# Per-group loading of the input rows, and the layer 1 and layer 2 parameter loads moved from the scalar queue to the sync queue

A Trainium2 kernel in raw Bass, reviewed for correctness before it was run.

## The reference

~~~python
import numpy as np
import jax
import jax.numpy as jnp
def _softmax(x, axis=-1):
    return jax.nn.softmax(x, axis=axis)
def _gelu(x):
    return jax.nn.gelu(x, approximate=True)
def _silu(x):
    return jax.nn.silu(x)
def _sigmoid(x):
    return jax.nn.sigmoid(x)
def _layernorm(x, axis=-1, eps=1e-05):
    m = jnp.mean(x, axis=axis, keepdims=True)
    v = jnp.var(x, axis=axis, keepdims=True)
    return (x - m) / jnp.sqrt(v + eps)
def _scatter_add(tgt, idx, src, axis=0):
    return tgt.at[idx].add(src)
def _segment_sum(src, seg, n):
    return jax.ops.segment_sum(src, seg, n)
kernel_name = 'mk_adj_preln_d4_adj_r2_4ffe2e'
def setup_inputs(seed: int=0):
    np.random.seed(seed)
    _w = jnp.asarray
    def _rec_inputs():
        import jax
        import jax.numpy as jnp
        _gk = jax.random.key(seed)
        x = 7.22e-05 + 1 * jax.random.normal(jax.random.fold_in(_gk, 1), (1354, 256), jnp.float32)
        _a = jax.random.bernoulli(jax.random.fold_in(_gk, 2), 0.0118168, (1354, 1354))
        _a = jnp.logical_or(_a, jnp.swapaxes(_a, -1, -2))
        _a = jnp.logical_or(_a, jnp.eye(1354, dtype=bool))
        _af = _a.astype(jnp.float32)
        _af = _af * jax.random.uniform(jax.random.fold_in(_gk, 3), (1354, 1354), jnp.float32, 0.05, 1)
        adj = _af
        return (x, adj)
    x, adj = _rec_inputs()
    def _L0_gnn_setup():
        import jax, jax.numpy as jnp
        import numpy as np
        N = 8192
        IN_F = 256
        OUT_F = 256
        key = jax.random.key(seed)
        k1, k2, k3, k4, k5 = jax.random.split(key, 5)
        stdv = 1.0 / np.sqrt(OUT_F)
        inp = {'input': jax.random.normal(k1, (N, IN_F), dtype=jnp.float32), 'adj': jax.random.uniform(k2, (N, N), dtype=jnp.float32), 'weight': jax.random.uniform(k3, (IN_F, OUT_F), dtype=jnp.float32, minval=-stdv, maxval=stdv), 'learnable_diag_1': 0.01 * jax.random.normal(k4, (IN_F,), dtype=jnp.float32), 'bias': jax.random.uniform(k5, (OUT_F,), dtype=jnp.float32, minval=-stdv, maxval=stdv)}
        return inp
    _L0_gnn_all = _L0_gnn_setup()
    _L0_gnn_in = {k: v for k, v in _L0_gnn_all.items() if k in ('weight', 'learnable_diag_1', 'bias')}
    del _L0_gnn_all
    def _L1_gnn_setup():
        import jax, jax.numpy as jnp
        import numpy as np
        N = 3072
        D_IN = 256
        D_OUT = 256
        DENSITY = 0.005
        key = jax.random.key(seed)
        ks = jax.random.split(key, 12)
        x = jax.random.normal(ks[0], (N, D_IN), dtype=jnp.float32)
        adj_a = (jax.random.uniform(ks[1], (N, N)) < DENSITY).astype(jnp.float32)
        adj_b = (jax.random.uniform(ks[2], (N, N)) < DENSITY).astype(jnp.float32)
        W_sa = jax.random.normal(ks[3], (D_IN, D_OUT), dtype=jnp.float32) * (1.414 / np.sqrt(D_IN + D_OUT))
        a_sa = jax.random.normal(ks[4], (1, 2 * D_OUT), dtype=jnp.float32) * (1.414 / np.sqrt(1 + 2 * D_OUT))
        stdv = 1.0 / np.sqrt(D_OUT)
        W_gcnb = jax.random.uniform(ks[5], (D_IN, D_OUT), minval=-stdv, maxval=stdv, dtype=jnp.float32)
        b_gcnb = jax.random.uniform(ks[6], (D_OUT,), minval=-stdv, maxval=stdv, dtype=jnp.float32)
        s = 1.0 / np.sqrt(2 * D_IN)
        Wa = jax.random.uniform(ks[7], (1, 2 * D_IN), minval=-s, maxval=s, dtype=jnp.float32)
        ba = jax.random.uniform(ks[8], (1,), minval=-s, maxval=s, dtype=jnp.float32)
        Wb = jax.random.uniform(ks[9], (1, 2 * D_IN), minval=-s, maxval=s, dtype=jnp.float32)
        bb = jax.random.uniform(ks[10], (1,), minval=-s, maxval=s, dtype=jnp.float32)
        return {'x': x, 'adj_a': adj_a, 'adj_b': adj_b, 'W_sa': W_sa, 'a_sa': a_sa, 'W_gcnb': W_gcnb, 'b_gcnb': b_gcnb, 'Wa': Wa, 'ba': ba, 'Wb': Wb, 'bb': bb}
    _L1_gnn_all = _L1_gnn_setup()
    _L1_gnn_in = {k: v for k, v in _L1_gnn_all.items() if k in ('W_sa', 'a_sa', 'W_gcnb', 'b_gcnb', 'Wa', 'ba', 'Wb', 'bb')}
    del _L1_gnn_all
    def _L2_gnn_setup():
        import jax, jax.numpy as jnp
        import numpy as np
        N, D_IN, D_ATTN, STEPS, P_NUC, TAU = (2048, 256, 64, 2, 0.9, 1.0)
        LN_EPS = 1e-05
        def _xavier(key, shape):
            fan_in, fan_out = (shape[-2], shape[-1])
            lim = np.sqrt(6.0 / (fan_in + fan_out))
            return jax.random.uniform(key, shape, jnp.float32, -lim, lim)
        def _adj_from_feats(Xa, W1, W2, W3):
            Q = Xa @ W1
            K = Xa @ W3
            logits = Q @ W2 @ K.T / TAU
            idx = jnp.argsort(-logits, axis=1)
            vals = jnp.take_along_axis(logits, idx, axis=1)
            csum = jnp.cumsum(jax.nn.softmax(vals, axis=1), axis=1)
            k_i = jnp.sum(csum < P_NUC, axis=1) + 1
            ranks = jnp.arange(logits.shape[1])[None, :]
            keep_sorted = ranks < k_i[:, None]
            inv = jnp.argsort(idx, axis=1)
            keep = jnp.take_along_axis(keep_sorted, inv, axis=1)
            masked = jnp.where(keep, logits, -jnp.inf)
            return jax.nn.softmax(masked, axis=1)
        key = jax.random.key(seed)
        ks = jax.random.split(key, 9)
        return {'X': jax.random.normal(ks[0], (N, D_IN), jnp.float32), 'S': jax.random.uniform(ks[1], (N, N), jnp.float32), 'W1': _xavier(ks[2], (D_IN, D_ATTN)), 'W2': _xavier(ks[3], (D_ATTN, D_ATTN)), 'W3': _xavier(ks[4], (D_IN, D_ATTN)), 'U1': _xavier(ks[5], (STEPS, D_IN, D_IN)), 'U2': _xavier(ks[6], (STEPS, D_IN, D_IN)), 'U3': _xavier(ks[7], (STEPS, D_IN, D_IN)), 'gamma': jnp.ones((D_IN,), jnp.float32), 'beta': jnp.zeros((D_IN,), jnp.float32)}
    _L2_gnn_all = _L2_gnn_setup()
    _L2_gnn_in = {k: v for k, v in _L2_gnn_all.items() if k in ('W1', 'W2', 'W3', 'U1', 'U2', 'U3', 'gamma', 'beta')}
    del _L2_gnn_all
    def _L3_gnn_setup():
        import jax, jax.numpy as jnp
        import numpy as np
        N = 4096
        D_IN = 256
        D_OUT = 256
        key = jax.random.key(seed)
        k1, k2, k3, k4 = jax.random.split(key, 4)
        x = jax.random.normal(k1, (N, D_IN), dtype=jnp.float32)
        adj = jax.random.uniform(k2, (N, N), dtype=jnp.float32)
        bound = 1.0 / np.sqrt(D_IN)
        W = jax.random.uniform(k3, (D_OUT, D_IN), minval=-bound, maxval=bound, dtype=jnp.float32)
        b = jax.random.uniform(k4, (D_OUT,), minval=-bound, maxval=bound, dtype=jnp.float32)
        return {'x': x, 'adj': adj, 'W': W, 'b': b}
    _L3_gnn_all = _L3_gnn_setup()
    _L3_gnn_in = {k: v for k, v in _L3_gnn_all.items() if k in ('W', 'b')}
    del _L3_gnn_all
    return {'x': x, 'adj': adj, 'L0_gnn_weight': _L0_gnn_in['weight'], 'L0_gnn_learnable_diag_1': _L0_gnn_in['learnable_diag_1'], 'L0_gnn_bias': _L0_gnn_in['bias'], 'L1_gnn_W_sa': _L1_gnn_in['W_sa'], 'L1_gnn_a_sa': _L1_gnn_in['a_sa'], 'L1_gnn_W_gcnb': _L1_gnn_in['W_gcnb'], 'L1_gnn_b_gcnb': _L1_gnn_in['b_gcnb'], 'L1_gnn_Wa': _L1_gnn_in['Wa'], 'L1_gnn_ba': _L1_gnn_in['ba'], 'L1_gnn_Wb': _L1_gnn_in['Wb'], 'L1_gnn_bb': _L1_gnn_in['bb'], 'L2_gnn_W1': _L2_gnn_in['W1'], 'L2_gnn_W2': _L2_gnn_in['W2'], 'L2_gnn_W3': _L2_gnn_in['W3'], 'L2_gnn_U1': _L2_gnn_in['U1'], 'L2_gnn_U2': _L2_gnn_in['U2'], 'L2_gnn_U3': _L2_gnn_in['U3'], 'L2_gnn_gamma': _L2_gnn_in['gamma'], 'L2_gnn_beta': _L2_gnn_in['beta'], 'L3_gnn_W': _L3_gnn_in['W'], 'L3_gnn_b': _L3_gnn_in['b']}
def reference(x, adj, L0_gnn_weight, L0_gnn_learnable_diag_1, L0_gnn_bias, L1_gnn_W_sa, L1_gnn_a_sa, L1_gnn_W_gcnb, L1_gnn_b_gcnb, L1_gnn_Wa, L1_gnn_ba, L1_gnn_Wb, L1_gnn_bb, L2_gnn_W1, L2_gnn_W2, L2_gnn_W3, L2_gnn_U1, L2_gnn_U2, L2_gnn_U3, L2_gnn_gamma, L2_gnn_beta, L3_gnn_W, L3_gnn_b):
    import jax
    import jax.numpy as jnp
    def _L0_gnn_ref(input, adj, weight, learnable_diag_1, bias):
        import jax, jax.numpy as jnp
        import numpy as np
        N = 8192
        IN_F = 256
        OUT_F = 256
        e1 = jnp.matmul(adj, input)
        e2 = e1 * (learnable_diag_1 + 1.0)
        return jnp.matmul(input - e2, weight) + bias
    def _L1_gnn_ref(x, adj_a, adj_b, W_sa, a_sa, W_gcnb, b_gcnb, Wa, ba, Wb, bb):
        import jax, jax.numpy as jnp
        import numpy as np
        N = 3072
        D_IN = 256
        D_OUT = 256
        DENSITY = 0.005
        type_sum_a = adj_a @ x
        type_sum_b = adj_b @ x
        attn_a = jax.nn.sigmoid(jnp.concatenate([type_sum_a, x], axis=1) @ Wa.T + ba)
        attn_b = jax.nn.sigmoid(jnp.concatenate([type_sum_b, x], axis=1) @ Wb.T + bb)
        h = x @ W_sa
        Hd = h.shape[1]
        s_left = h @ a_sa[0, :Hd]
        s_right = h @ a_sa[0, Hd:]
        scores = s_left[:, None] + s_right[None, :]
        e = jnp.where(adj_a != 0, jnp.exp(-jax.nn.leaky_relu(scores, 0.01)), 0.0)
        attn = e / (jnp.sum(e, axis=1, keepdims=True) + 1e-05)
        x_a = attn @ h
        x_b = adj_b @ (x @ W_gcnb) + b_gcnb
        return jax.nn.sigmoid(attn_a * x_a + attn_b * x_b)
    def _L2_gnn_ref(X, S, W1, W2, W3, U1, U2, U3, gamma, beta):
        import jax, jax.numpy as jnp
        import numpy as np
        N, D_IN, D_ATTN, STEPS, P_NUC, TAU = (2048, 256, 64, 2, 0.9, 1.0)
        LN_EPS = 1e-05
        def _xavier(key, shape):
            fan_in, fan_out = (shape[-2], shape[-1])
            lim = np.sqrt(6.0 / (fan_in + fan_out))
            return jax.random.uniform(key, shape, jnp.float32, -lim, lim)
        def _adj_from_feats(Xa, W1, W2, W3):
            Q = Xa @ W1
            K = Xa @ W3
            logits = Q @ W2 @ K.T / TAU
            idx = jnp.argsort(-logits, axis=1)
            vals = jnp.take_along_axis(logits, idx, axis=1)
            csum = jnp.cumsum(jax.nn.softmax(vals, axis=1), axis=1)
            k_i = jnp.sum(csum < P_NUC, axis=1) + 1
            ranks = jnp.arange(logits.shape[1])[None, :]
            keep_sorted = ranks < k_i[:, None]
            inv = jnp.argsort(idx, axis=1)
            keep = jnp.take_along_axis(keep_sorted, inv, axis=1)
            masked = jnp.where(keep, logits, -jnp.inf)
            return jax.nn.softmax(masked, axis=1)
        n = X.shape[0]
        S = S + jnp.eye(n, dtype=X.dtype)
        Rf = S / jnp.clip(S.sum(axis=1, keepdims=True), 1e-12)
        Rb = S / jnp.clip(S.sum(axis=0), 1e-12)[:, None]
        Xf, Xb, Xa = (X, X, X)
        Z = jnp.zeros_like(X)
        for s in range(STEPS):
            A = _adj_from_feats(Xa, W1, W2, W3)
            Xf = Rf @ Xf
            Xb = Rb @ Xb
            Xa = A @ Xa
            Z = Z + (Xf @ U1[s] + Xb @ U2[s] + Xa @ U3[s])
        Y = X + Z
        mu = Y.mean(axis=-1, keepdims=True)
        var = Y.var(axis=-1, keepdims=True)
        return (Y - mu) / jnp.sqrt(var + LN_EPS) * gamma + beta
    def _L3_gnn_ref(x, adj, W, b):
        import jax, jax.numpy as jnp
        import numpy as np
        N = 4096
        D_IN = 256
        D_OUT = 256
        a = adj + jnp.eye(adj.shape[0], dtype=adj.dtype)
        d = jnp.sum(a, axis=1) ** (-0.5)
        a_norm = d[:, None] * a * d[None, :]
        support = a_norm @ x
        out = support @ W.T + b
        out = jax.nn.relu(out)
        return out
    h = jnp.maximum(_layernorm(x, axis=-1), 0.0)
    x = x + _L0_gnn_ref(h, adj, L0_gnn_weight, L0_gnn_learnable_diag_1, L0_gnn_bias)
    h = jnp.maximum(_layernorm(x, axis=-1), 0.0)
    x = x + _L1_gnn_ref(h, adj, adj, L1_gnn_W_sa, L1_gnn_a_sa, L1_gnn_W_gcnb, L1_gnn_b_gcnb, L1_gnn_Wa, L1_gnn_ba, L1_gnn_Wb, L1_gnn_bb)
    h = jnp.maximum(_layernorm(x, axis=-1), 0.0)
    x = x + _L2_gnn_ref(h, adj, L2_gnn_W1, L2_gnn_W2, L2_gnn_W3, L2_gnn_U1, L2_gnn_U2, L2_gnn_U3, L2_gnn_gamma, L2_gnn_beta)
    h = jnp.maximum(_layernorm(x, axis=-1), 0.0)
    x = x + _L3_gnn_ref(h, adj, L3_gnn_W, L3_gnn_b)
    return x
_drawn_inputs = setup_inputs
def setup_inputs(seed=0):
    import zlib
    import numpy as np
    out = dict(_drawn_inputs(seed))
    spreads = {'L2_gnn_gamma': (1.0, 0.2), 'L2_gnn_beta': (0.0, 0.341)}
    factors = {'L0_gnn_learnable_diag_1': 5.873,
     'L0_gnn_bias': 6.399,
     'L1_gnn_W_sa': 3.304,
     'L1_gnn_a_sa': 36.99,
     'L1_gnn_b_gcnb': 60.547,
     'L1_gnn_Wa': 64.0,
     'L1_gnn_Wb': 64.0,
     'L2_gnn_W1': 3.868,
     'L3_gnn_b': 8.0}
    for name, (base, spread) in spreads.items():
        noise = np.random.default_rng([zlib.crc32(name.encode()), seed]).standard_normal(out[name].shape)
        drawn = base * np.exp(spread * noise) if base else spread * noise
        out[name] = jnp.asarray(drawn.astype(out[name].dtype))
    for name, factor in factors.items():
        out[name] = (out[name] * factor).astype(out[name].dtype)
    return out
~~~

## The kernel before

This version passed the check below.

Parts that the change does not touch are left out, as marked.

~~~python
from contextlib import ExitStack
import numpy as np
import concourse.bass as bass
from concourse import mybir
P = 128
ALU = mybir.AluOpType
ACT = mybir.ActivationFunctionType
F32 = mybir.dt.float32
F32R = mybir.dt.float32r
BF16 = mybir.dt.bfloat16
F16 = mybir.dt.float16
I32 = mybir.dt.int32
U32 = mybir.dt.uint32
AX_X = mybir.AxisListType.X
BANK = 512
LN_EPS = 1e-5
SOFT_EPS = 1e-5
SLOPE = 0.01
P_NUC = 0.9
STEPS = 2
PAIRS = (1, 6)
MORE_PAIRS = 2
GU_PROBES = range(0, 3)
SFB_PROBES = range(3, 13)
GU_EARLY = 6
SHARED = 4
BELOW = 1.0 - 2.0 ** -24
FULL_PROBES = 40
FIRST_PROBE = 12.0
AHEAD = 6.0
CLIP_LO, CLIP_HI = 0.04, 0.9
HUGE = 1e30
def gnn_stack(nc, x, adj, w0, diag1, bias0, w_sa, a_sa, w_gcnb, b_gcnb, wa, ba, wb, bb,
              w1, w2, w3, u1, u2, u3, gamma, beta, w_l3, b_l3, out):
    N, D = x.shape
    NT = -(-N // P)
    TAIL = N - (NT - 1) * P
    C = D // P
    A = w1.shape[1]
    GROUPS = [range(g, min(g + 4, NT)) for g in range(0, NT, 4)]
    SLICES = [(s, min(BANK, N - s)) for s in range(0, N, BANK)]
    LEAST = (1.0 - P_NUC) / N * 0.999
    def rows(t):
        return P if t < NT - 1 else TAIL
    def width(group):
        return sum(rows(t) for t in group)
    with ExitStack() as ctx:
        def sb(name, shape, dt=F32):
            return ctx.enter_context(nc.sbuf_tensor(name, shape, dt))
        def shared(name, shape, parts_name):
            with nc.sbuf_tensor(name, shape, F32) as plain:
# ... lines 52 to 54 left out
        def sem(name):
            return ctx.enter_context(nc.semaphore(name))
# ... lines 57 to 59 left out
        wide, wide_parts = shared("wide", [P, 5672], "wide_parts")
        xres, scratch_parts = shared("xres", [P, NT, D], "scratch_parts")
        h = sb("h", [P, NT, D])
        y, y_parts = shared("y", [P, NT, D], "y_parts")
        hT = sb("hT", [P, C, N])
        gT, gT_parts = shared("gT", [P, 2 * NT * P], "gT_parts")
        wb1 = sb("wb1", [P, C, 2 * D])
        wb2 = sb("wb2", [P, C, 2 * D + 5])
        rowv = sb("rowv", [P, 3, D])
        part = sb("part", [P, 2, D])
        w13 = sb("w13", [P, C, 3 * A])
        w2s = sb("w2s", [A, 2 * A])
        ident = sb("ident", [P, P])
        ident_parts = sb("ident_parts", [P, P], F32R)
# ... lines 74 to 76 left out
        top8 = sb("top8", [P, 2, NT, 8])
        cols = sb("cols", [P, 16])
        sq32 = sb("sq32", [P, 2, 32])
        flag = sb("flag", [1, 8])
# ... lines 81 to 84 left out
        ps = ctx.enter_context(nc.psum_tensor("ps", [P, 8, BANK], F32))
        psf = ps[:].rearrange("p b n -> p (b n)")
        x2_dram = nc.dram_tensor("x2_rows", (N, D), F32).ap()
        yflat = y[:].rearrange("p t n -> p (t n)")
        v0 = wide[:, 0:NT * (D + 2)].rearrange("p (t n) -> p t n", n=D + 2)
        hh1 = wide[:, NT * (D + 2):NT * (2 * D + 3)].rearrange("p (t n) -> p t n", n=D + 1)
        fb = wide[:, 0:NT * 2 * D].rearrange("p (t n) -> p t n", n=2 * D)
        x3 = wide[:, 0:NT * D].rearrange("p (t n) -> p t n", n=D)
        scratch = xres[:].rearrange("p t n -> p (t n)")
        masked = scratch[:, 0:N]
        dumps = (masked, scratch[:, N:2 * N], gT[:, 0:N])
        qT = scratch[0:A, 0:N]
        other = (waste, scratch[:, N:N + N // 2].bitcast(BF16))
        order = scratch[:, N + N // 2:2 * N].bitcast(F16)
        late = scratch[:, N + N // 2:2 * N].bitcast(BF16)
        left = gT[:, 0:N]
        adj_high = probs_parts[:].rearrange("p (t n) -> p t n", t=NT)
        adj_low = adjT_parts[:].rearrange("p (t n) -> p t n", t=NT)
        v_high = y_parts[:].rearrange("p (t n) -> p t n", t=NT)
        v_low = wide_parts[:, NT * D:2 * NT * D].rearrange("p (t n) -> p t n", t=NT)
        qw_parts = gT_parts[:, 0:N]
        k_high = gT_parts[:, N:2 * N]
        k_low = scratch_parts[:, N:2 * N]
        sxT = yflat.rearrange("p (t c n) -> p t c n", t=NT, c=C)
        pT = gT[:].rearrange("p (s t n) -> p s t n", s=2, t=NT)
        wsaT = yflat[:, 0:C * D].rearrange("p (c n) -> p c n", c=C)
        w_left = yflat[:, C * D:C * D + C * P].rearrange("p (c n) -> p c n", c=C)
        xa_row = part
        wl3 = wb2[:, 1, 0:2 * D].rearrange("p (s n) -> p s n", s=2)
        names = ("mean var std rstd shift rowsum col0 col1 col2 rinv cinv dnode zsum nmax goal least "
                 "lo mhi hi mlo probe mass reached missed s1 s2 w1 w2 f1 f2 tstar allow kept kinv above open dinv "
                 "spred ssum scount tneg nudge").split()
        S = {n: stat[:, i, :] for i, n in enumerate(names)}
        def pair(first):
            return stat[:, names.index(first):names.index(first) + 2, :]
        lo_mhi, hi_mlo, probe_mass, verdicts, chosen, gaps = map(pair, "lo hi probe reached s1 w1".split())
        x_in = sem("x_in")
        adj_in = [sem(f"adj_in{t}") for t in range(NT)]
        l0_in = sem("l0_in")
        l1_in = sem("l1_in")
        l2_in = sem("l2_in")
        u12_in = sem("u12_in")
        u12b_in = sem("u12b_in")
        u3_in = sem("u3_in")
        w3_in = sem("w3_in")
        vec_in = sem("vec_in")
        x2_out = sem("x2_out")
        x2_in = sem("x2_in")
        y_out = sem("y_out")
        ident_ready = sem("ident_ready")
        ones_set = sem("ones_set")
        stats_set = sem("stats_set")
        scale_ready = sem("scale_ready")
        std_ready = sem("std_ready")
        rstd_ready = sem("rstd_ready")
        h_ready = sem("h_ready")
        rows_turned = sem("rows_turned")
        hT_ready = sem("hT_ready")
        adj_turned = sem("adj_turned")
        adjT_ready = sem("adjT_ready")
        wd_ready = sem("wd_ready")
        hw_made = sem("hw_made")
        hw_taken = sem("hw_taken")
        v_made = sem("v_made")
        v_taken = sem("v_taken")
        bias_added = sem("bias_added")
        l0_made = sem("l0_made")
        l0_taken = sem("l0_taken")
        wsa_turned = sem("wsa_turned")
        wsaT_ready = sem("wsaT_ready")
# ... lines 155 to 223 left out
        class Chain:
            def __init__(self, eng, own):
                self.eng, self.own, self.counts, self.base = eng, own, {}, None
            def link(self, ins):
                n = self.counts[self.own] = self.counts.get(self.own, 0) + 1
                ins.then_inc(self.own, 1)
                self.eng.wait_ge(self.own, n if self.base is None else self.base + n)
            def lag(self, ins):
                n = self.counts[self.own] = self.counts.get(self.own, 0) + 1
                ins.then_inc(self.own, 1)
                if n > 1:
                    self.eng.wait_ge(self.own, n - 1 if self.base is None else self.base + (n - 1))
            def tell(self, ins, other):
                n = self.counts[other] = self.counts.get(other, 0) + 1
                ins.then_inc(other, 1)
                self.eng.wait_ge(other, n)
        adj_rows = [adj[t * P:t * P + rows(t), :] for t in range(NT)]
        Q_BANKS, K_BANKS = (0, 1, 6), (2, 3, 7)
        V3_BANKS = (0, 1, 2, 3, 0, 1, 2, 3, 0, 1, 0)
        L3_BANKS = (2, 3, 6, 7, 0, 1, 4, 5)
        def turn_bank(g, c):
            return 4 + 2 * (g % 2) + c
        def out_bank(m):
            return 5 + m % 2
        def row_tiles(dram):
            full = (NT - 1) * P
            return (dram[0:full, :].rearrange("(t p) d -> p t d", p=P), dram[full:N, :])
        def chunks(w):
            return w.rearrange("(c p) n -> p c n", p=P)
        def bcast(v):
            return v.partition_broadcast(P)
        block = ctx.enter_context(nc.Block())
        @block.sync
        def _(sp):
            xm, xt = row_tiles(x)
            sp.dma_start(xres[:, 0:NT - 1, :], xm).then_inc(x_in, 16)
            sp.dma_start(xres[0:TAIL, NT - 1, :], xt).then_inc(x_in, 16)
            for t in range(NT):
                sp.dma_start(probs[0:rows(t), t, :], adj_rows[t]).then_inc(adj_in[t], 16)
            sp.wait_ge(v_taken, NT)
            for k, u in enumerate((u1, u2)):
                sp.dma_start(wb1[:, :, k * D:(k + 1) * D], chunks(u[0])).then_inc(u12_in, 16)
            sp.wait_ge(hh_made, NT)
            for k, u in enumerate((u1, u2)):
                sp.dma_start(wb2[:, :, k * D:(k + 1) * D], chunks(u[1])).then_inc(u12b_in, 16)
            for t in range(NT):
                sp.wait_ge(x2_ready, t + 1)
                sp.dma_start(x2_dram[t * P:t * P + rows(t), :], xres[0:rows(t), t, :]).then_inc(x2_out, 16)
            sp.wait_ge(gu_made, 2 * NT)
            for s in range(STEPS):
                sp.dma_start(wb1[:, :, s * D:(s + 1) * D], chunks(u3[s])).then_inc(u3_in, 16)
            sp.dma_start(wl3, chunks(w_l3)).then_inc(w3_in, 16)
            sp.wait_ge(x2_ready, NT)
            for k, v in enumerate((gamma, beta, b_l3)):
                sp.dma_start(rowv[:, k, :], bcast(v)).then_inc(vec_in, 16)
            sp.wait_ge(sfb_made, NT)
            sp.wait_ge(x2_out, 16 * NT)
            xm, xt = row_tiles(x2_dram)
            sp.dma_start(x3[:, 0:NT - 1, :], xm).then_inc(x2_in, 16)
            sp.dma_start(x3[0:TAIL, NT - 1, :], xt).then_inc(x2_in, 16)
            for t in range(NT):
                sp.wait_ge(out_ready, t + 1)
                sp.dma_start(out[t * P:t * P + rows(t), :], xres[0:rows(t), t, :]).then_inc(y_out, 16)
            sp.wait_ge(y_out, 16 * NT)
        @block.gpsimd
        def _(pool):
            ch = Chain(pool, pool_step)
            ch.link(nc.gpsimd.memset(ident[:], 0.0))
            ch.tell(nc.gpsimd.affine_select(out=ident[:], in_=ident[:], compare_op=ALU.not_equal, fill=1.0,
                                            base=0, pattern=[[-1, P]], channel_multiplier=1), ident_ready)
            ch.tell(nc.gpsimd.memset(v0[:, :, D:D + 1], 1.0), ones_set)
            ch.tell(nc.gpsimd.memset(hh1[:, :, D:D + 1], 1.0), ones_set)
            pool.wait_ge(l0_in, 16 * 3)
            pool.wait_ge(h_ready, NT)
            for t in range(NT):
                r = rows(t)
                ch.tell(nc.gpsimd.tensor_tensor(xres[0:r, t, :], xres[0:r, t, :], rowv[0:r, 0, :], ALU.add),
                        bias_added)
            def add_part(n, t):
# ... lines 303 to 321 left out
            for t in range(NT):
                r = rows(t)
                ch.tell(nc.gpsimd.tensor_tensor(x3[0:r, t, :], x3[0:r, t, :], rowv[0:r, 1, :], ALU.add),
                        x2_biased)
            for t in range(NT):
# ... lines 327 to 331 left out
        def _(pe):
            def bank(b, r, n, at=0):
                return ps[0:r, b, at:at + n]
            def product(dst, pairs):
                for k, (lhsT, rhs) in enumerate(pairs):
                    last = pe.matmul(dst, lhsT, rhs, start=(k == 0), stop=(k == len(pairs) - 1))
                return last
            def turn_rows(k, g):
                group = GROUPS[g]
                pe.wait_ge(h_ready, NT * k + group[-1] + 1)
                if g == 2:
                    pe.wait_ge(hT_ready, 6 * k + 2)
                for c in range(C):
                    for q, t in enumerate(group):
                        r = rows(t)
                        last = pe.transpose(bank(turn_bank(g, c), P, r, q * P), h[0:r, t, c * P:(c + 1) * P],
# ... lines 348 to 352 left out
            pe.wait_ge(ident_ready, 1)
            for g in range(len(GROUPS)):
                turn_rows(0, g)
            pe.wait_ge(wd_ready, 1)
# ... lines 357 to 367 left out
            n = 0
            for group in GROUPS:
                for jt in range(NT):
                    if jt == 0:
                        for t in group:
                            pe.wait_ge(adj_in[t], 16)
                    if n == 2:
                        pe.wait_ge(hw_taken, NT)
                        pe.wait_ge(v_taken, NT)
                    if n >= 8:
                        pe.wait_ge(adjT_ready, n - 7)
                    for q, t in enumerate(group):
                        r = rows(t)
                        last = pe.transpose(bank(ring[n % 8], rows(jt), r, q * P),
# ... lines 382 to 393 left out
            def layer1_rows(tiles):
                for t in tiles:
                    r, b = rows(t), 2 * (t % 2)
                    hs = [hT[:, c, t * P:t * P + r] for c in range(C)]
                    if t >= 2:
                        pe.wait_ge(xg_taken, t - 1)
                    product(bank(b + 1, r, D + 5), [(hs[c], wb2[:, c, D:2 * D + 5]) for c in range(C)]
                            ).then_inc(xg_made, 1)
                    if t >= 2:
                        pe.wait_ge(hh_taken, t - 1)
                    product(bank(b, r, D), [(hs[c], wb2[:, c, 0:D]) for c in range(C)]).then_inc(hh_made, 1)
            for it in range(NT):
                if it >= 4:
                    pe.wait_ge(l0_taken, it - 3)
                product(bank(it % 4, rows(it), D + 1), adj_pairs(it, v0, n=D + 1)).then_inc(l0_made, 1)
                if it == 0:
                    pe.wait_ge(l1_in, 16 * 11)
                    for e in range(C):
                        for c in range(C):
# ... lines 413 to 454 left out
            def logits(step):
                for k, (s, n) in enumerate(SLICES):
                    pe.wait_ge(qk_taken, 9 * step + 2 * k + 1)
                    product(bank(Q_BANKS[k], 2 * A, n), [(w2s[:], qT[:, s:s + n])]).then_inc(qk_made, 1)
                pe.wait_ge(qk_taken, 9 * step + 9)
                for it in range(NT):
# ... lines 461 to 468 left out
            def turn_weights(step, t):
# ... lines 470 to 472 left out
                for g, group in enumerate(GROUPS):
                    job = 3 * m + g
                    if job >= 5:
                        pe.wait_ge(pT_ready, job - 4)
                    for q, jt in enumerate(group):
                        last = pe.transpose(bank(job % 5, rows(jt), r, q * P),
                                            probs[0:r, t, jt * P:jt * P + rows(jt)], ident[0:r, 0:r])
# ... lines 480 to 507 left out
            pe.wait_ge(mix_ready, NT)
            pe.wait_ge(l2_in, 16 * 5)
            turn_rows(2, 1)
            pe.wait_ge(hT_ready, 14)
# ... lines 512 to 518 left out
            for jt in range(NT):
                r = rows(jt)
                for c in range(C):
                    xs = h[0:r, jt, c * P:(c + 1) * P]
                    for k, (s, n) in enumerate(SLICES):
                        pe.matmul(bank(3 * c + k, P, n), xs, adjT[0:r, jt, s:s + n], start=(jt == 0), stop=False)
            for c in range(C):
                for k, (s, n) in enumerate(SLICES):
                    pe.matmul(bank(3 * c + k, P, n), ident[:], hT[:, c, s:s + n],
                              start=False, stop=True).then_inc(sx_made, 1)
            pe.wait_ge(sx_taken, 2 * len(SLICES))
            pe.wait_ge(u12_in, 32)
            pe.wait_ge(u12b_in, 32)
            def sx_times_u(tiles):
                for t in tiles:
                    r = rows(t)
                    for k, w in enumerate((wb1, wb2)):
                        if t >= 2:
                            pe.wait_ge(gu_taken, t - 1)
# ... lines 538 to 542 left out
            pe.wait_ge(xaT_ready, NT)
            for g in range(len(GROUPS)):
                project(g)
            logits(1)
# ... lines 547 to 579 left out
            def layer3_sum(it, jts, first, last):
                r, b = rows(it), L3_BANKS[it % 8]
                pairs = []
                for jt in jts:
                    cut = (slice(0, rows(jt)), jt, slice(it * P, it * P + r))
                    v = (slice(0, rows(jt)), jt)
                    pairs += [(adj_high[cut], v_high[v]), (adj_high[cut], v_low[v]), (adj_low[cut], v_high[v])]
                if last:
                    pairs += [(ident_parts[0:r, 0:r], v_high[0:r, it, :]), (ident_parts[0:r, 0:r], v_low[0:r, it, :])]
                for k, (lhsT, rhs) in enumerate(pairs):
                    ins = pe.matmul(bank(b, r, D), lhsT, rhs, start=(first and k == 0),
                                    stop=(last and k == len(pairs) - 1))
                if last:
                    ins.then_inc(l3_made, 1)
            pe.wait_ge(ax_added, NT - 1)
            turn_rows(3, 0)
            pe.wait_ge(hT_ready, 20)
            layer3_rows(GROUPS[0])
            pe.wait_ge(ax_added, NT)
            turn_rows(3, 1)
            pe.wait_ge(hT_ready, 22)
            layer3_rows(GROUPS[1])
            early = range(0, GROUPS[1][-1] + 1)
            pe.wait_ge(v3_taken, early[-1] + 1)
            pe.wait_ge(ident_split, 1)
            pe.wait_ge(adj_low_ready, early[-1] + 1)
            for it in range(4):
                layer3_sum(it, early, True, False)
            turn_rows(3, 2)
            pe.wait_ge(hT_ready, 24)
            layer3_rows(GROUPS[2])
            pe.wait_ge(v3_taken, NT)
            pe.wait_ge(adj_low_ready, NT)
            for it in range(4):
                layer3_sum(it, GROUPS[2], False, True)
            for it in range(4, NT):
                if it >= 8:
                    pe.wait_ge(l3_taken, it - 7)
                layer3_sum(it, range(NT), True, True)
        @block.scalar
        def _(act):
            ch = Chain(act, act_step)
            act.dma_start(wb1[:, :, 0:D], chunks(w0)).then_inc(l0_in, 16)
            act.dma_start(cols[:, 6:6 + C], diag1.rearrange("(c p) -> p c", p=P)).then_inc(l0_in, 16)
            act.dma_start(rowv[:, 0, :], bcast(bias0)).then_inc(l0_in, 16)
            act.dma_start(wb2[:, :, 0:D], chunks(w_sa)).then_inc(l1_in, 16)
            act.dma_start(wb2[:, :, D:2 * D], chunks(w_gcnb)).then_inc(l1_in, 16)
            for k, w in enumerate((wa, wb)):
                for s in range(2):
                    act.dma_start(wb2[:, :, 2 * D + k + 2 * s],
                                  w[0, s * D:(s + 1) * D].rearrange("(c p) -> p c", p=P)).then_inc(l1_in, 16)
            for s in range(2):
                act.dma_start(cols[:, s:2 * C:2],
                              a_sa[0, s * D:(s + 1) * D].rearrange("(c p) -> p c", p=P)).then_inc(l1_in, 16)
            act.dma_start(rowv[:, 1, :], bcast(b_gcnb)).then_inc(l1_in, 16)
            act.dma_start(cols[:, 8:9], bcast(ba)).then_inc(l1_in, 16)
            act.dma_start(cols[:, 9:10], bcast(bb)).then_inc(l1_in, 16)
            act.dma_start(w13[:, :, 0:A], chunks(w1)).then_inc(l2_in, 16)
            for s in range(2):
                act.dma_start(w13[:, :, (1 + s) * A:(2 + s) * A], chunks(w3)).then_inc(l2_in, 16)
                act.dma_start(w2s[:, s * A:(s + 1) * A], w2).then_inc(l2_in, 16)
            def norm_root(g):
                some = slice(GROUPS[g][0], GROUPS[g][-1] + 1)
                act.wait_ge(scale_ready, ch.counts.get(std_ready, 0) + 1)
                ch.tell(nc.scalar.activation(S["std"][:, some], S["var"][:, some], ACT.Sqrt, bias=cols[:, 10:11]),
                        std_ready)
            def norm_apply(g, dst, src, func, done, free=None):
                act.wait_ge(rstd_ready, ch.counts[std_ready])
                if free is not None:
                    act.wait_ge(*free)
                for t in GROUPS[g]:
                    r = rows(t)
                    ch.tell(nc.scalar.activation(dst[0:r, t, :], src[0:r, t, :], func,
                                                 bias=S["shift"][0:r, t:t + 1], scale=S["rstd"][0:r, t:t + 1]), done)
            def norm_rows(g, *args, **kwargs):
                norm_root(g)
                norm_apply(g, *args, **kwargs)
            for g in range(len(GROUPS)):
                norm_rows(g, h, xres, ACT.Relu, h_ready)
            act.wait_ge(ones_set, 1)
            for t in range(NT):
                r = rows(t)
                act.wait_ge(v_made, t + 1)
                ch.tell(nc.scalar.copy(v0[0:r, t, 0:D], ps[0:r, 2 * (t % 3) + 1, 0:D]), v_taken)
            ring = [6, 7, 0, 1, 2, 3, 4, 5]
            n = 0
            for g, group in enumerate(GROUPS):
                w = width(group)
                for jt in range(NT):
                    r = rows(jt)
                    act.wait_ge(adj_turned, n + 1)
                    ch.tell(nc.scalar.activation(adjT[0:r, jt, g * BANK:g * BANK + w], ps[0:r, ring[n % 8], 0:w],
                                                 ACT.Copy, accum_out=S[f"col{g}"][0:r, jt:jt + 1]), adjT_ready)
                    n += 1
# ... lines 674 to 677 left out
            def take_hh(tiles):
                for t in tiles:
                    r = rows(t)
                    act.wait_ge(hh_made, t + 1)
                    ch.tell(nc.scalar.copy(hh1[0:r, t, 0:D], ps[0:r, 2 * (t % 2), 0:D]), hh_taken)
            norm_rows(0, h, xres, ACT.Relu, h_ready)
            norm_rows(1, h, xres, ACT.Relu, h_ready)
            take_left(0)
            norm_rows(2, h, xres, ACT.Relu, h_ready)
            take_hh(GROUPS[0])
            take_left(1)
# ... lines 689 to 701 left out
            ch.tell(nc.scalar.activation(gates[:], gates[:], ACT.Sigmoid), gates_ready)
            for g, group in enumerate(GROUPS):
                for t in group:
                    r = rows(t)
                    act.wait_ge(mix_ready, t + 1)
                    ch.tell(nc.scalar.activation(y[0:r, t, :], y[0:r, t, :], ACT.Sigmoid), sig_ready)
                norm_rows(g, h, xres, ACT.Relu, h_ready)
            def softmax_rows(step):
                for k, (s, n) in enumerate(SLICES):
                    act.wait_ge(qk_made, 9 * step + 2 * k + 2)
                    ch.tell(nc.scalar.copy(k_high[:, s:s + n], ps[:, K_BANKS[k], 0:n]), high_ready)
                for k, (s, n) in enumerate(SLICES):
                    act.wait_ge(qk_made, 9 * step + 6 + k + 1)
                    ch.tell(nc.scalar.copy(qw_parts[:, s:s + n], ps[:, Q_BANKS[k], 0:n]), high_ready)
# ... lines 716 to 722 left out
            def share_mass(n):
                act.wait_ge(probe_ready, n + 1)
                for t in range(NT - SHARED, NT):
# ... lines 726 to 731 left out
                    if t < NT - 1:
                        ch.link(ins)
                    else:
                        ch.tell(ins, share_ready)
            parts = [0]
# ... lines 737 to 755 left out
            def turned_weights(step, t):
                r = rows(t)
                m = step * NT + t
                for g, group in enumerate(GROUPS):
                    job = 3 * m + g
                    act.wait_ge(p_turned, job + 1)
                    b = job % 5
                    if m >= 2 and g == 0:
                        act.wait_ge(ax_made, m - 1)
                    full = [jt for jt in group if rows(jt) == P]
                    k = len(full)
                    src = ps[:, b, 0:k * P].rearrange("p (q n) -> p q n", n=P)[:, :, 0:r]
                    ins = nc.scalar.copy(pT[:, m % 2, group[0]:group[0] + k, 0:r], src)
                    if k == len(group):
                        ch.tell(ins, pT_ready)
                    else:
                        ch.link(ins)
                        jt = group[-1]
                        ch.tell(nc.scalar.copy(pT[0:rows(jt), m % 2, jt, 0:r],
                                               ps[0:rows(jt), b, k * P:k * P + r]), pT_ready)
# ... lines 776 to 778 left out
            for c in range(C):
                for k, (s, n) in enumerate(SLICES):
                    act.wait_ge(sx_made, 3 * c + k + 1)
                    tiles = range(s // P, -(-(s + n) // P))
                    full = [t for t in tiles if rows(t) == P]
                    src = ps[:, 3 * c + k, 0:len(full) * P].rearrange("p (t n) -> p t n", n=P)
                    ins = nc.scalar.copy(sxT[:, full[0]:full[-1] + 1, c, :], src)
                    if len(full) < len(tiles):
                        ch.link(ins)
                        ins = nc.scalar.copy(sxT[:, NT - 1, c, 0:TAIL],
                                             ps[:, 3 * c + k, len(full) * P:len(full) * P + TAIL])
                    ch.tell(ins, sx_taken)
            def take_gu(t):
# ... lines 792 to 825 left out
            def spread(k, among, tiles):
                if k not in among:
                    return tiles[0:0]
                k, n = k - among[0], len(among)
                return tiles[len(tiles) * k // n:len(tiles) * (k + 1) // n]
            probes = 1 + 2 * PAIRS[1]
            for k in range(probes):
# ... lines 833 to 872 left out
        @block.vector
        def _(dve):
            ch = Chain(dve, dve_step)
            V = nc.vector
            ch.link(V.memset(stat[:], 1.0))
            ch.link(V.memset(top8[:], 1.0))
            ch.link(V.memset(gates[:], 0.0))
            ch.link(V.memset(ones[:], 1.0))
            ch.link(V.memset(gpre[:], 0.0))
            ch.link(V.memset(cols[:, 10:11], LN_EPS))
            ch.link(V.memset(sq32[:], 0.0))
            def stats_of(src, t, finish=True):
                r = rows(t)
                ch.link(V.bn_stats(bn6[0:r, :], src))
                aggr = V.bn_aggr(stat[0:r, 0:2, t], bn6[0:r, :])
                for g, group in enumerate(GROUPS):
                    if t == group[-1]:
                        ch.tell(aggr, scale_ready)
                        if finish:
                            finish_stats(g)
                        return
                ch.link(aggr)
            def finish_stats(g):
                some = slice(GROUPS[g][0], GROUPS[g][-1] + 1)
                dve.wait_ge(std_ready, ch.counts[scale_ready])
                ch.link(V.reciprocal(S["rstd"][:, some], S["std"][:, some]))
                ch.tell(V.scalar_tensor_tensor(S["shift"][:, some], S["mean"][:, some], -1.0, S["rstd"][:, some],
                                               ALU.mult, ALU.mult), rstd_ready)
            def take_turned(k, g):
                w = width(GROUPS[g])
                for c in range(C):
                    dve.wait_ge(rows_turned, 6 * k + g * C + c + 1)
                    ch.tell(V.tensor_copy(hT[:, c, g * BANK:g * BANK + w], ps[:, turn_bank(g, c), 0:w]), hT_ready)
            dve.wait_ge(x_in, 32)
            for t in range(NT):
                stats_of(xres[0:rows(t), t, :], t)
            dve.wait_ge(l0_in, 16 * 3)
            ch.link(V.tensor_scalar(cols[:, 6:6 + C], cols[:, 6:6 + C], 1.0, None, ALU.add))
            for c in range(C):
                ins = V.tensor_scalar(wb1[:, c, D:2 * D], wb1[:, c, 0:D], cols[:, 6 + c:7 + c], None, ALU.mult)
                if c < C - 1:
                    ch.link(ins)
                else:
                    ch.tell(ins, wd_ready)
            for g in range(len(GROUPS)):
                take_turned(0, g)
            for t in range(NT):
                r = rows(t)
                dve.wait_ge(hw_made, t + 1)
                dve.wait_ge(bias_added, t + 1)
                ch.tell(V.tensor_tensor(xres[0:r, t, :], xres[0:r, t, :], ps[0:r, 2 * (t % 3), 0:D], ALU.add),
                        hw_taken)
            for t in range(NT):
                r = rows(t)
                dve.wait_ge(l0_made, t + 1)
                ch.link(V.tensor_tensor(xres[0:r, t, :], xres[0:r, t, :], ps[0:r, t % 4, 0:D], ALU.subtract))
                ch.tell(V.tensor_copy(S["rowsum"][0:r, t:t + 1], ps[0:r, t % 4, D:D + 1]), l0_taken)
                stats_of(xres[0:r, t, :], t)
                if t == 0:
                    dve.wait_ge(wsa_turned, 1)
                    ch.tell(V.tensor_copy(wsaT, ps[:, 6, :].rearrange("p (c n) -> p c n", c=C)), wsaT_ready)
                if t == 2:
                    dve.wait_ge(wlr_made, 1)
                    for c in range(C):
                        ch.link(V.memset(w_left[:, c, :], 1.0))
                        ch.link(V.tensor_scalar(w_left[:, c, :], w_left[:, c, :], ps[:, 7, 2 * c:2 * c + 1], None, ALU.mult))
                        ins = V.tensor_copy(wb2[:, c, 2 * D + 4:2 * D + 5], ps[:, 7, 2 * c + 1:2 * c + 2])
                        if c < C - 1:
                            ch.link(ins)
                        else:
                            ch.tell(ins, wlr_ready)
                if t == 7:
                    take_turned(1, 0)
            def take_xg(tiles):
                for t in tiles:
# ... lines 948 to 951 left out
                    ch.tell(V.tensor_copy(gpre[0:r, t, :], ps[0:r, b, D + 2:D + 5]), xg_taken)
            dve.wait_ge(l1_in, 16 * 11)
            take_turned(1, 1)
            take_xg(GROUPS[0])
# ... lines 956 to 975 left out
            for t in range(NT):
                r = rows(t)
                dve.wait_ge(xb_made, t + 1)
                ch.link(V.tensor_tensor(y[0:r, t, :], ps[0:r, t % 8, 0:D], rowv[0:r, 1, :], ALU.add))
                ch.tell(V.tensor_tensor(gates[0:r, t, :], ps[0:r, t % 8, D:D + 2], gpre[0:r, t, 0:2], ALU.add),
                        xb_taken)
            ch.link(V.tensor_scalar(gates[:, :, 0], gates[:, :, 0], cols[:, 8:9], None, ALU.add))
            ch.tell(V.tensor_scalar(gates[:, :, 1], gates[:, :, 1], cols[:, 9:10], None, ALU.add), gates_pre)
            dve.wait_ge(gates_ready, 1)
            def mix(t):
# ... lines 986 to 994 left out
            def residual(t):
                r = rows(t)
                dve.wait_ge(sig_ready, t + 1)
                ch.tell(V.tensor_tensor(xres[0:r, t, :], xres[0:r, t, :], y[0:r, t, :], ALU.add), x2_ready)
                stats_of(xres[0:r, t, :], t)
            for t in range(NT + 1):
                if t < NT:
# ... lines 1002 to 1009 left out
            def project_out(step):
                for k, (s, n) in enumerate(SLICES):
                    dve.wait_ge(qk_made, 9 * step + 2 * k + 1)
                    ch.tell(V.tensor_copy(qT[:, s:s + n], ps[0:A, Q_BANKS[k], 0:n]), qk_taken)
                    dve.wait_ge(high_ready, 6 * step + k + 1)
                    ch.tell(V.tensor_tensor(k_low[:, s:s + n], ps[:, K_BANKS[k], 0:n], k_high[:, s:s + n],
                                            ALU.subtract), qk_taken)
                for k, (s, n) in enumerate(SLICES):
                    dve.wait_ge(high_ready, 6 * step + 3 + k + 1)
                    low = qw_parts[A:P, s:s + n]
# ... lines 1020 to 1027 left out
            def mass_above(c, limit, mass):
                for t in range(NT):
                    r = rows(t)
                    (c.link if t == NT - 1 else c.lag)(
                        V.scalar_tensor_tensor(dumps[t % 2][0:r, :], probs[0:r, t, :], limit[0:r, t:t + 1],
                                               probs[0:r, t, :], ALU.is_ge, ALU.mult,
                                               accum_out=mass[0:r, t:t + 1]))
            theirs = slice(NT - SHARED, NT)
            def show_limit(limit):
                V.tensor_scalar(S["spred"][:, theirs], limit[:, theirs], -BELOW, None, ALU.mult).then_inc(
                    probe_ready, 1)
            def mass_shared(c, limit, n):
                show_limit(limit)
                for t in range(NT - SHARED):
                    (c.link if t == NT - SHARED - 1 else c.lag)(
                        V.scalar_tensor_tensor(dumps[t % 2], probs[:, t, :], limit[:, t:t + 1], probs[:, t, :],
                                               ALU.is_ge, ALU.mult, accum_out=S["mass"][:, t:t + 1]))
# ... lines 1045 to 1049 left out
            def narrow(c, shared=None):
                if shared is None:
                    mass_above(c, S["probe"], S["mass"])
                else:
                    mass_shared(c, S["probe"], shared)
                c.lag(V.tensor_tensor(S["reached"], S["mass"], S["goal"], ALU.is_ge))
# ... lines 1056 to 1101 left out
            PROBE = NT + 6
            MORE_PAIR = 2 * PROBE + 2 + 8
            PAIR = 2 * (PROBE - SHARED + 2) + 2 + 8
# ... lines 1105 to 1250 left out
INS = ("x", "adj", "L0_gnn_weight", "L0_gnn_learnable_diag_1", "L0_gnn_bias", "L1_gnn_W_sa", "L1_gnn_a_sa",
# ... lines 1252 to 1254 left out
def kernel(**inputs):
# ... lines 1256 to 1260 left out
    for name in INS:
        a = np.ascontiguousarray(inputs[name])
        arrays[f"in_{name}"] = a
        args.append(nc.dram_tensor(f"in_{name}", a.shape, mybir.dt.from_np(a.dtype), kind="ExternalInput").ap())
    out = nc.dram_tensor("out_rows", inputs["x"].shape, F32, kind="ExternalOutput").ap()
# ... lines 1266 to 1269 left out
~~~

## The change

The first normalization should start as soon as the first four row tiles of `x` have arrived, instead of waiting for all eleven. The load of `x` is therefore cut by `GROUPS`, each group with its own semaphore, and the vector engine waits group by group. The sixteen loads of layer 1 and layer 2 parameters move from the scalar engine to the sync engine, behind the adjacency rows. The scalar engine then reaches its first square root sooner, and early bandwidth goes to `x` and `adj`.

~~~diff
--- before.py
+++ after.py
@@ -117,9 +117,9 @@
         S = {n: stat[:, i, :] for i, n in enumerate(names)}
         def pair(first):
             return stat[:, names.index(first):names.index(first) + 2, :]
         lo_mhi, hi_mlo, probe_mass, verdicts, chosen, gaps = map(pair, "lo hi probe reached s1 w1".split())
-        x_in = sem("x_in")
+        x_in = [sem(f"x_in{g}") for g in range(len(GROUPS))]
         adj_in = [sem(f"adj_in{t}") for t in range(NT)]
         l0_in = sem("l0_in")
         l1_in = sem("l1_in")
         l2_in = sem("l2_in")
@@ -255,12 +255,32 @@
         block = ctx.enter_context(nc.Block())
         @block.sync
         def _(sp):
             xm, xt = row_tiles(x)
-            sp.dma_start(xres[:, 0:NT - 1, :], xm).then_inc(x_in, 16)
-            sp.dma_start(xres[0:TAIL, NT - 1, :], xt).then_inc(x_in, 16)
+            for g, group in enumerate(GROUPS):
+                full = [t for t in group if rows(t) == P]
+                some = slice(full[0], full[-1] + 1)
+                sp.dma_start(xres[:, some, :], xm[:, some, :]).then_inc(x_in[g], 16)
+                if len(full) < len(group):
+                    sp.dma_start(xres[0:TAIL, NT - 1, :], xt).then_inc(x_in[g], 16)
             for t in range(NT):
                 sp.dma_start(probs[0:rows(t), t, :], adj_rows[t]).then_inc(adj_in[t], 16)
+            sp.dma_start(wb2[:, :, 0:D], chunks(w_sa)).then_inc(l1_in, 16)
+            sp.dma_start(wb2[:, :, D:2 * D], chunks(w_gcnb)).then_inc(l1_in, 16)
+            for k, w in enumerate((wa, wb)):
+                for s in range(2):
+                    sp.dma_start(wb2[:, :, 2 * D + k + 2 * s],
+                                  w[0, s * D:(s + 1) * D].rearrange("(c p) -> p c", p=P)).then_inc(l1_in, 16)
+            for s in range(2):
+                sp.dma_start(cols[:, s:2 * C:2],
+                              a_sa[0, s * D:(s + 1) * D].rearrange("(c p) -> p c", p=P)).then_inc(l1_in, 16)
+            sp.dma_start(rowv[:, 1, :], bcast(b_gcnb)).then_inc(l1_in, 16)
+            sp.dma_start(cols[:, 8:9], bcast(ba)).then_inc(l1_in, 16)
+            sp.dma_start(cols[:, 9:10], bcast(bb)).then_inc(l1_in, 16)
+            sp.dma_start(w13[:, :, 0:A], chunks(w1)).then_inc(l2_in, 16)
+            for s in range(2):
+                sp.dma_start(w13[:, :, (1 + s) * A:(2 + s) * A], chunks(w3)).then_inc(l2_in, 16)
+                sp.dma_start(w2s[:, s * A:(s + 1) * A], w2).then_inc(l2_in, 16)
             sp.wait_ge(v_taken, NT)
             for k, u in enumerate((u1, u2)):
                 sp.dma_start(wb1[:, :, k * D:(k + 1) * D], chunks(u[0])).then_inc(u12_in, 16)
             sp.wait_ge(hh_made, NT)
@@ -621,24 +641,8 @@
             ch = Chain(act, act_step)
             act.dma_start(wb1[:, :, 0:D], chunks(w0)).then_inc(l0_in, 16)
             act.dma_start(cols[:, 6:6 + C], diag1.rearrange("(c p) -> p c", p=P)).then_inc(l0_in, 16)
             act.dma_start(rowv[:, 0, :], bcast(bias0)).then_inc(l0_in, 16)
-            act.dma_start(wb2[:, :, 0:D], chunks(w_sa)).then_inc(l1_in, 16)
-            act.dma_start(wb2[:, :, D:2 * D], chunks(w_gcnb)).then_inc(l1_in, 16)
-            for k, w in enumerate((wa, wb)):
-                for s in range(2):
-                    act.dma_start(wb2[:, :, 2 * D + k + 2 * s],
-                                  w[0, s * D:(s + 1) * D].rearrange("(c p) -> p c", p=P)).then_inc(l1_in, 16)
-            for s in range(2):
-                act.dma_start(cols[:, s:2 * C:2],
-                              a_sa[0, s * D:(s + 1) * D].rearrange("(c p) -> p c", p=P)).then_inc(l1_in, 16)
-            act.dma_start(rowv[:, 1, :], bcast(b_gcnb)).then_inc(l1_in, 16)
-            act.dma_start(cols[:, 8:9], bcast(ba)).then_inc(l1_in, 16)
-            act.dma_start(cols[:, 9:10], bcast(bb)).then_inc(l1_in, 16)
-            act.dma_start(w13[:, :, 0:A], chunks(w1)).then_inc(l2_in, 16)
-            for s in range(2):
-                act.dma_start(w13[:, :, (1 + s) * A:(2 + s) * A], chunks(w3)).then_inc(l2_in, 16)
-                act.dma_start(w2s[:, s * A:(s + 1) * A], w2).then_inc(l2_in, 16)
             def norm_root(g):
                 some = slice(GROUPS[g][0], GROUPS[g][-1] + 1)
                 act.wait_ge(scale_ready, ch.counts.get(std_ready, 0) + 1)
                 ch.tell(nc.scalar.activation(S["std"][:, some], S["var"][:, some], ACT.Sqrt, bias=cols[:, 10:11]),
@@ -902,10 +906,12 @@
                 w = width(GROUPS[g])
                 for c in range(C):
                     dve.wait_ge(rows_turned, 6 * k + g * C + c + 1)
                     ch.tell(V.tensor_copy(hT[:, c, g * BANK:g * BANK + w], ps[:, turn_bank(g, c), 0:w]), hT_ready)
-            dve.wait_ge(x_in, 32)
-            for t in range(NT):
+            for t in range(NT):
+                for g, group in enumerate(GROUPS):
+                    if t == group[0]:
+                        dve.wait_ge(x_in[g], 32 if NT - 1 in group else 16)
                 stats_of(xres[0:rows(t), t, :], t)
             dve.wait_ge(l0_in, 16 * 3)
             ch.link(V.tensor_scalar(cols[:, 6:6 + C], cols[:, 6:6 + C], 1.0, None, ALU.add))
             for c in range(C):
~~~

## The check

The check is the build for the chip, then a run in the instruction-level simulator with its race detector on. The run must end, and the outputs must be finite and agree with the reference within bounds. The ways it can end:

A. it passes
B. a data race: two accesses to the same memory (SBUF, PSUM or DRAM) that nothing orders, a PSUM bank conflict among them
C. a semaphore race: a wait that different increments can meet, or an increment or clear that is not ordered with a wait and can change what the wait sees
D. deadlock or hang: instructions wait on each other for ever, whether the build finds the cycle, the simulator stops, or the run times out
E. NaN or inf turns up in an output or on the way
F. wrong values: finite, but they differ from the reference by more than the check allows
G. a read of memory that was never written or still holds another tile's data, or an access out of bounds
H. the build refuses the kernel: no space, an operand or instruction that the hardware rules do not allow, or a check of the builder such as low-precision accumulation
I. the chip stops the program with an error

## The review, before the run

With N = 1354 and D = 256, NT is 11, TAIL is 74 and `GROUPS` is 0–3, 4–7, 8–10.

**Shapes of the split load.** For groups 0 and 1 `full` is the whole group, so the slices are 0:4 and 4:8. For group 2 `full` is [8, 9], the slice is 8:10, and the extra transfer fills `xres[0:TAIL, NT - 1, :]`. `xm` has ten tiles, so `xm[:, some, :]` stays in bounds. The four destinations are disjoint and cover everything the two old transfers covered.

**Counts on `x_in[g]`.** Groups 0 and 1 receive 16 and the wait is 16. Group 2 receives 16 + 16, and `32 if NT - 1 in group else 16` gives 32 because 10 is in the group. Each wait is for the full sum of its semaphore, so no partial completion can satisfy it. Separate semaphores are what make the early wait for group 0 sound.

**Readers of `xres` on other engines.** The scalar engine reads tiles of group g in `norm_apply` only after `act.wait_ge(rstd_ready, ch.counts[std_ready])`. The vector engine raises that count in `finish_stats(g)`, after it has passed `x_in[g]` at the group's first tile. The pool engine writes `xres` only after `pool.wait_ge(h_ready, NT)`, which implies all three groups. The early start therefore loses no ordering. A use of `x_in` as a single semaphore in the omitted lines would break the build, but every first-layer reader shown goes through `rstd_ready` or `h_ready`.

**Vector/scalar handshake.** `stats_of` already stopped at each group's end to wait for `std_ready`. The new waits sit before tiles 0, 4 and 8 and depend only on transfers that the sync engine issues without a prior wait. No cycle arises.

**Counts on `l1_in` and `l2_in`.** The sync block issues 2 + 4 + 2 + 3 = 11 transfers on `l1_in`, matching `16 * 11` on the tensor and vector engines. It issues 1 + 2·2 = 5 on `l2_in`, matching `16 * 5`. The scalar block drops exactly those sixteen, so nothing is counted twice.

**Destinations of the moved loads.** `wb2`, `cols[:, 0:4]`, `cols[:, 8:10]`, `rowv[:, 1, :]`, `w13` and `w2s` have no earlier user in the code shown. The early memset writes `cols[:, 10:11]`, and the scalar queue still writes `cols[:, 6:8]` and `rowv[:, 0, :]`, all disjoint. Issuing a transfer from the scalar engine never meant its data had landed, so no scalar instruction could have relied on the old position. Readers still go through `l1_in` and `l2_in`.

**Later overwrites.** The reload of `wb2` with `u[1]` waits for `hh_made` at NT, and the tensor engine raises that after its `l1_in` wait. The reload of `rowv` rows waits for `x2_ready` at NT, raised by the vector engine after its own `l1_in` wait. Both write-after-write pairs stay ordered.

**Position in the sync queue.** The moved transfers come before `sp.wait_ge(v_taken, NT)`, the first wait in that block, so nothing can hold them back. Placed after that wait they would only have been later; here they trail about 7 MB of `adj`. The tensor engine needs them only at `it == 0` of the layer 0 sum, after the adjacency transposes.

**Build rules.** All moved transfers are fp32 to fp32 without accumulate or transpose. The Trainium skill's "DMA: Bandwidth & Descriptors" page treats sync and scalar issue alike as hardware descriptor generation, so the strided and broadcast forms remain as legal as before. The new local names in the sync block (`g`, `group`, `full`, `some`, `w`) shadow nothing it uses. Two more semaphores are added; the visible list is below the 256 on the core, of which some are reserved.

**Numerics.** No arithmetic changes.

The place that deserves least trust is the per-group hand-over from `x_in[g]` to the scalar and pool readers, since one wide wait used to cover it all. The chain above closes it.

Chances: A 93%, B 2%, C 1%, D 1%, E 0.5%, F 0.5%, G 0.5%, H 1%, I 0.5%.

Forecast: A

## The result

The version passed the check.

## Which parts matter

Each of these was run through the same check:

- the change without its part at lines 625 to 640 (from `act.dma_start(wb2[:, :, 0:D], chunks(w_sa)).then_inc(l1_in, 16)`) of the kernel before: failed with a data race ("RaceCondition: Single-core race (core 0) / WRITE(wb2) without proper synchronization with prior op WRITE(wb2) that updates l1_in to 16, but this WRITE only waited on l1_in >= 0. Both are SDMA packets (numbered per (queue, engine) ring, over the whole run, in the order their producers registered them): prior is packets on HWDGE queue of Activation (qActDynamicHW) engines 0,1,2,3,4,5,6,7,8,9,10,11,12,13,14,15 (#3 on engine 0); current is packets on HWDGE queue of SP (qSPDynamicHW) engines 0,1,2,3,4,5,6,7,8,9,10,11,12,13,14,15 (#15 on engine 0): different D")

## Why

The change holds because every moved or divided transfer has one issuer, its own bytes, and a consumer that waits for the full sum of its semaphore.

**One issuer per destination.** This is the only place a run decides. The sync block now issues eleven loads on `l1_in` and five on `l2_in`, and the scalar block no longer issues them. With the scalar copies kept, the check failed with a data race: "WRITE(wb2) without proper synchronization with prior op WRITE(wb2) that updates l1_in to 16, but this WRITE only waited on l1_in >= 0".

The ring numbers in that message fit the code, if each transfer is counted once from zero. The Activation queue's #3 follows three `l0_in` loads, so it is the `w_sa` load. The SP queue's #15 follows four `x` transfers and eleven `adj` transfers, so it is the moved `w_sa` load.

Both copies carry the same data, yet nothing orders the two writes. Duplicates would also have given `l1_in` twenty-two transfers against a wait of `16 * 11`, so that wait could pass on a mixture of them. The run stopped at the data race, so this second effect is not run.

**The sums.** `pe.wait_ge(l1_in, 16 * 11)` and `dve.wait_ge(l1_in, 16 * 11)` ask for 176, and eleven transfers bring 176. `pe.wait_ge(l2_in, 16 * 5)` asks for 80, and five bring 80. Several transfers share each semaphore, but each of these waits asks for the full sum, so no partial completion can satisfy it.

**The divided load of `x`.** Group 0 covers tiles 0–3, group 1 tiles 4–7, group 2 tiles 8–10. The first two semaphores get 16 each. The third gets 32, from tiles 8–9 and from the 74-row tail. The line `dve.wait_ge(x_in[g], 32 if NT - 1 in group else 16)` matches each total.

A wait of 16 for the last group would be unsafe. By the Trainium skill's "DMA: Bandwidth & Descriptors" page, a transfer issued from the sync engine that uses k engines has 16 − k added to its semaphore at once. For 74 partitions k is 2, so 14 arrives early, and two engines of the other transfer would complete the 16. One shared `x_in` with rising thresholds has the same weakness. Both slips are not run.

**Other users of `xres`.** The scalar engine reads group g after `act.wait_ge(rstd_ready, ch.counts[std_ready])`. The vector engine reaches that increment in `finish_stats(g)`, after `x_in[g]`. The pool engine writes `xres` after `pool.wait_ge(h_ready, NT)`, which needs all three groups.

**Reloads of the same buffers.** The second load of `wb2` follows `sp.wait_ge(hh_made, NT)`. The function that raises `hh_made`, `layer1_rows`, is defined directly before the loop whose trip `it == 0` waits for `l1_in`, so every call comes after that wait. The new `rowv` rows follow `sp.wait_ge(x2_ready, NT)`, raised by the vector engine after its own `l1_in` wait.

**No cycle.** The moved loads stand before `sp.wait_ge(v_taken, NT)`, the first wait of the sync block, so no wait in that block can delay them.

**Not settled.** No run leaves out a part of the division of `x`, so its necessity and each of its waits rest on reading plus the overall pass. No timing is shown, so whether the first normalization starts sooner is open.

## On a chip

The pass leaves the purpose of the change open: no measured time is shown for the earlier start or for the parameter loads queued behind `adj`. For correctness, the skill page on DMA says that only the full completion sum means the data has landed, whatever the order in which transfers finish, and the code waits for full sums on `x_in[g]`, `l1_in` and `l2_in`; no chip run is shown.

## The review in hindsight

The forecast was right. The step that decided it is the count on both sides of the move: the sync block issues eleven and five transfers, and "The scalar block drops exactly those sixteen, so nothing is counted twice." The run that kept the scalar copies shows that the pass depends on this removal.

The review put that step in terms of counts only. It listed the moved destinations against their earlier users, but did not say that a leftover copy would be an unordered second write to `wb2`, which is what the tool reported. This affects the explanation of a slip, not the forecast.

Its least-trusted place, the hand-over from `x_in[g]` to the scalar and pool engines, was closed with the correct lines (`rstd_ready` through `finish_stats(g)`, and `h_ready` at `NT`). No run tests that place in isolation.

## What to carry to other kernels

When a load moves from one issuing engine to another, check that the old issue is gone as well as that the new one is present: two copies of the same load from two queues are an unordered pair of writes unless a completion wait stands between them, even when they carry the same data. Then recount the transfers on each semaphore against every wait on it. When one load becomes several, give each part that is waited for separately its own semaphore and wait for its full sum, because a partial count does not say which bytes have landed.
